# A change to a kernel

A Trainium2 kernel in raw Bass. Each change is traced through the code before it is run; then its result is given, and at the end why.

## The inputs

From the reference program:

~~~python
kernel_name = 'mk_conv_attn_hybrid_d2_conv_nchw384_r2_262ab9'
~~~

The reference program's inputs, by name, type and shape:

~~~text
x: float32 [32, 192, 32, 32]
L0_conv_w_qkv: float32 [576, 192]
L0_conv_b_qkv: float32 [576]
L0_conv_temperature: float32 [8, 1, 1]
L0_conv_w_proj: float32 [192, 192]
L0_conv_b_proj: float32 [192]
L1_attn_Wq: float32 [192, 192]
L1_attn_Wk: float32 [192, 192]
L1_attn_Wv: float32 [192, 192]
L1_ffn_W1: float32 [768, 192]
L1_ffn_b1: float32 [768]
L1_ffn_W2: float32 [192, 768]
L1_ffn_b2: float32 [192]
~~~

## The kernel

This version passes the check below. Parts that the changes do not touch are left out, as marked.

~~~python
from contextlib import ExitStack
import numpy as np
import concourse.bass as bass
from concourse import mybir
F32 = mybir.dt.float32
F16 = mybir.dt.float16
BF16 = mybir.dt.bfloat16
ALU = mybir.AluOpType
ACT = mybir.ActivationFunctionType
AX = mybir.AxisListType
RMAX = bass.bass_isa.ReduceOp.max
RADD = bass.bass_isa.ReduceOp.add
P = 128
C = 192
CH = C // 2
NTOK = 1024
TT = NTOK // P
XH = 8
XD = C // XH
NH = 6
D = C // NH
HID = 4 * C
MH = HID // P
NGROUPS = 5
LN_EPS = 1e-5
Q_EPS = 1e-5
QB = 128.0
NORM_EPS2 = 1e-24
MASKED = -1e30
WTOP = 16.0
UNITS = NH * TT
U2 = 2 * UNITS
K2 = U2 // 3
TILES = [(0, 7), (1, 6), (2, 5), (3, 4)]
AHEAD = 2
PV_AT, OT_AT, BACK_AT = (7, 9), (8, 10), (9, 11)
LAST_SLOT = 6 * (K2 // 2 - 1) + BACK_AT[1]
RING = 4
STACKS = 8 * 16
def qtile(n):
    return TILES[n // 6 % 4][n % 2]
def triple_of(n):
    return 2 * (n // 6) + n % 2
def unit_of(k, hh):
    return 6 * (k // 2) + k % 2 + 2 * hh
def triples_at(slot, at):
    return [k for k in range(K2) if 6 * (k // 2) + at[k % 2] == slot]
def transposed():
    out = []
    for slot in range(LAST_SLOT + 1):
        m = slot - AHEAD
        if 0 <= m < U2:
            out += [(slot, "p", m, c0, min(4, qtile(m) + 1 - c0)) for c0 in range(0, qtile(m) + 1, 4)]
        out += [(slot, "o", k, 0, 0) for k in triples_at(slot, BACK_AT)]
    return out
CHUNKS = transposed()
PT_PER = len(CHUNKS) // 2
assert len(CHUNKS) % 2 == 0
STEPS = ["xt0", "xt1", "xt2", "xt3", "g0", "g1", "wg0", "wg1", "na", "rb", "u", "mt", "t0", "t1", "t2", "t3",
         "z0", "z1", "z2", "z3", "qk0", "qk1", "qk2", "qk3", "qk4", "qk5", "v0", "v1", "v2", "v3"]
FREES = {"wg0": 2, "wg1": 2, "mt": 2}
XSOFT = 9
FRONT_STEPS = len(STEPS)
NEEDS = {"g0": "xt3", "wg0": "g1", "na": "wg1", "mt": "u", "t0": "mt", "qk0": "z3"}
def bank_of(step):
    return STEPS.index(step) % 2
def freed(step):
    i = STEPS.index(step)
    return sum(FREES.get(s, 1) for s in STEPS[i % 2:i + 1:2])
FRONT_FREES = [freed(STEPS[-2]), freed(STEPS[-1])]
assert FRONT_STEPS % 2 == 0
SLOTS = {"xt0": 0, "xt1": 1, "xt2": 2, "xt3": 3, "g0a": 4, "g0": 5, "g1a": 6, "g1": 7, "wg0": 9, "wg1": 10,
         "na": 11, "rb": 14, "u": 17, "mt": 18, "t0": 19, "t1": 20, "t2": 21, "t3": 22, "z0": 28, "z1": 29,
         "z2": 30, "z3": 31, "qk0": 32, "qk1": 33, "qk2": 34, "qk3": 35, "qk4": 36, "qk5": 37, "v0": 38, "v1": 39,
         "v2": 40, "v3": 41}
SMALL_SLOTS = {"norms": 12, "rdiag": 13, "logits": 15, "xexp": 16, "attn": 16.5, "ln_stats": 23, "ln_norm": 25}
def hybrid_kernel(nc, x, wa, wb, wv, wpt, bp, temp, w3, w1, b1, w2, b2, out):
    B = x.shape[0]
    GS = B // NGROUPS
    assert GS % 2 == 0 and B - NGROUPS * GS == 2
    ctx = ExitStack()
    with ctx:
        def sb(name, shape, dt=F32):
            return ctx.enter_context(nc.sbuf_tensor(name, shape, dt))
        def sem(name):
            return ctx.enter_context(nc.semaphore(name))
        ident = sb("ident", [P, P])
        ident16 = sb("ident16", [P, P], F16)
        identb = sb("identb", [P, P], BF16)
        causal = sb("causal", [P, P], BF16)
        ones = sb("ones", [CH + 1, CH])
        epst = sb("epst", [P, TT])
        halfneg = sb("halfneg", [P, TT])
        WT = sb("WT", [CH + 1, 2, 2 * C])
        WV = sb("WV", [CH, 2, C + 1])
        WPT = sb("WPT", [CH, 2, C])
        IADD = sb("IADD", [CH + 1, 2, C])
# ... lines 98 to 106 left out
        X = sb("X", [CH + 1, 2, NTOK])
        XT = sb("XT", [P, TT, C + 1])
        Z = XT[:, :, 0:C]
        zt = sb("zt", [P, 3, NTOK], F16)
        small = zt[:, :, :].rearrange("p a b -> p (a b)").bitcast(F32)
        G = small[0:CH + 1, 0:2 * (C + 1)].rearrange("p (a b) -> p a b", a=2)
        TK = small[0:CH + 1, 386:386 + 2 * C].rearrange("p (a b) -> p a b", a=2)
        U = small[0:CH, 770:770 + 2 * C].rearrange("p (a b) -> p a b", a=2)
        LOG = small[0:CH, 1154:1154 + 2 * CH].rearrange("p (a b) -> p a b", a=2)
        NK = sb("NK", [CH, 4])
        RD = sb("RD", [CH, 2, CH])
        ATT = RD
        MT = sb("MT", [CH + 1, 2, C])
        hi_z = sb("hi_z", [P, 3 * NTOK], F16)
        QKH = hi_z[:, :].rearrange("p (a b) -> p a b", a=3)
        zcat = hi_z[:, :].rearrange("p (a b) -> p a b", a=TT)
        PROD = hi_z[0:CH + 1, :].bitcast(F32)[:, 0:4 * C].rearrange("p (a b) -> p a b", a=2)
        T0 = sb("T0", [P, 2, TT, C])
        QS0 = sb("QS0", [P, NH, NTOK], F16)
        KS0 = sb("KS0", [P, NH, NTOK], F16)
        V0 = sb("V0", [P, TT, C])
        odd = sb("odd", [P, GS * 3 * NTOK if GS * 3 * NTOK > 18432 else 18432], F16)
        QS1 = odd[:, 0:6144].rearrange("p (a b) -> p a b", a=NH)
        KS1 = odd[:, 6144:12288].rearrange("p (a b) -> p a b", a=NH)
        QKL = odd[:, 12288:15360].rearrange("p (a b) -> p a b", a=3)
        V1 = odd[:, 15360:18432].bitcast(F32).rearrange("p (a b) -> p a b", a=TT)
        QS, KS, V = [QS0, QS1], [KS0, KS1], [V0, V1]
        Z2 = odd[:, 0:GS * 3 * NTOK].rearrange("p (b h j n) -> p b h j n", b=GS, h=2, j=3)
        Y2 = odd[:, 0:GS * 3 * NTOK].bitcast(F32).rearrange("p (b h n) -> p b h n", b=GS, h=2)
        T1 = sb("T1", [P, GS, TT, C])
        T1H = T1[:, :, :, :].rearrange("p b (h t) c -> p b h (t c)", h=2)
        work = sb("work", [P, 9216])
        PS = [work[:, 0:1024].rearrange("p (a b) -> p a b", a=2), work[:, 1024:3072].rearrange("p (a b) -> p a b", a=2)]
        PTS = [work[:, 3072:5120].rearrange("p (a b) -> p a b", a=RING),
               work[:, 5120:9216].rearrange("p (a b) -> p a b", a=RING)]
        H = work[:, 0:6144].rearrange("p (h m n) -> p h m n", h=2, m=MH)
        JUNK = work[:, 0:2048].rearrange("p (a b) -> p a b", a=4)
        OS = work[0:CH, 0:2048].rearrange("p (h c n) -> p h c n", h=2, c=2)
        OT = work[:, 2048:2048 + 2 * 4 * C].rearrange("p (h n) -> p h n", h=2)
# ... lines 146 to 148 left out
        stats = sb("stats", [P, TT, 6])
# ... lines 150 to 171 left out
        S = ctx.enter_context(nc.psum_tensor("S", [P, 2, 1024], F32))
        PT = [ctx.enter_context(nc.psum_tensor(f"PT{i}", [P, 512], F32)) for i in range(2)]
        OUT = ctx.enter_context(nc.psum_tensor("OUT", [P, 512], F32))
        FR = ctx.enter_context(nc.psum_tensor("FR", [P, 512], F32))
        FB = [FR[:, :], S[:, 0, 512:1024]]
        Y = [S[:, i // 2, 512 * (i % 2):512 * (i % 2) + 512] for i in range(4)]
        ZP = [FR[:, :], OUT[:, :]]
# ... lines 179 to 191 left out
        ln_step = sem("ln_step")
        rstd_made = sem("rstd_made")
        zlo_made = sem("zlo_made")
# ... lines 195 to 205 left out
        ln2_step = sem("ln2_step")
        rstd2_made = sem("rstd2_made")
        z2lo_made = sem("z2lo_made")
# ... lines 209 to 228 left out
        def groups(e, body, tail):
            with e.Fori(0, NGROUPS) as g:
                with e.Fori(0, GS // 2) as p:
                    body(e.snap(g * (GS // 2) + p), p)
                tail(g)
        LAST = NGROUPS * GS // 2
        def after(pair, u, per, n):
            return pair * (2 * per) + (u * per + n)
        def wait_freed(e, pair, u, step, less=0):
            b = bank_of(step)
            e.wait_ge(front_free[b], after(pair, u, FRONT_FREES[b], freed(step) - less))
        def of_pair(pair, per, n):
            return pair * per + n
        def fronts_at(slot, run, parts, fronts):
            for u in range(fronts):
                for name, at in parts:
                    if UNITS * u + int(at) == slot:
                        run(name, u)
        def by_act(i, chunk):
            return chunk[1] == "p" and chunk[3] > 0
        def pt_copy(eng, copy, pair, i):
            _, _, m, c0, k = CHUNKS[i]
            eng.wait_ge(pt_full[i % 2], of_pair(pair, PT_PER, i // 2 + 1))
            if m >= 2 * RING:
                eng.wait_ge(pv_made, of_pair(pair, K2, triple_of(m - 2 * RING) + 1))
            copy(PTS[m % 2][:, m // 2 % RING, P * c0:P * (c0 + k)], PT[i % 2][:, 0:P * k]).then_inc(pt_free[i % 2], 1)
        def chunks_at(slot):
            return [(i, c) for i, c in enumerate(CHUNKS) if c[0] == slot]
        def alone(e):
            e.sem_inc(passed, 1)
        block = ctx.enter_context(nc.Block())
        @block.sync
        def _(sp):
            for dst, src in ((WT[0:CH + 1, 0, :], wa), (WT[0:CH, 1, :], wb), (WV[:, :, :], wv), (WPT[:, :, :], wpt),
                             (tempc[:, :], temp), (W3f[:, :, :], w3), (W1f[:, :, :], w1), (B1[:, :], b1),
                             (W2f[:, :, :], w2), (B2[:, :], b2)):
                sp.dma_start(dst, src).then_inc(w_in, 16)
            sp.wait_ge(cst_made, 11)
            sp.dma_start(IADD[CH:CH + 1, 0, :], bp).then_inc(bias_in, 16)
            def load_x(b):
                sp.dma_start(X[0:CH, :, :], x[b].rearrange("(c p) n -> p c n", p=CH)).then_inc(x_in, 16)
            def front(pair, u, more):
                if more:
                    sp.wait_ge(front_full, after(pair, u, FRONT_STEPS, STEPS.index("t3") + 1))
                    load_x(pair * 2 + (u + 1))
                sp.wait_ge(qklo_made, after(pair, u, 6, 6))
                for grp in range(2):
                    for r, stack, srcs in ((grp, QS, (QKH, QKL, QKH, QKL)), (2 + grp, KS, (QKH, QKH, QKL, QKL))):
                        for part in range(4):
                            sp.dma_start(stack[u % 2][32 * part:32 * part + 32, 3 * grp:3 * grp + 3, :],
                                         srcs[part][32 * r:32 * r + 32, :, :]).then_inc(stacked[grp], 16)
            def store(b, hf, n):
                sp.wait_ge(os_made, n)
                sp.dma_start(out[b].rearrange("(c p) n -> p c n", p=CH)[:, :, 512 * hf:512 * hf + 512],
                             OS[:, hf, :, :]).then_inc(stored, 16)
# ... lines 284 to 286 left out
            def pair_body(pair, p):
                for u in range(2):
                    front(pair, u + 1, True)
            def group_tail(g):
                with sp.Fori(0, GS) as b:
                    for hf in range(2):
                        store(g * GS + b, hf, g * (2 * GS) + b * 2 + (hf + 1))
# ... lines 294 to 300 left out
        def _(pool):
# ... lines 302 to 320 left out
                               pattern=[[0, 2], [XD, CH // XD], [0, XD]], channel_multiplier=-1).then_inc(cst_made, 1)
            pool.tensor_copy(ident16[:, :], ident[:, :]).then_inc(cst_made, 1)
            pool.tensor_copy(identb[:, :], ident[:, :]).then_inc(cst_made, 1)
            pool.wait_ge(prep, 3)
            pool.partition_all_reduce(amax, sc[:, 33:36], P, RMAX).then_inc(prep_all, 1)
            pool.wait_ge(prep, 3 + 2 * NGROUPS)
            pool.partition_all_reduce(sc[:, 10:20], sc[:, 36:46], P, RADD).then_inc(prep_all, 1)
            pool.wait_ge(prep, 3 + 2 * NGROUPS + 3)
            pool.tensor_tensor(qkback, qkprod, half, ALU.pow).then_inc(prep_all, 1)
            def front(pair, u):
                pool.wait_ge(norm2_made, after(pair, u, 1, 1))
                pool.tensor_tensor(NK[:, :], NK[:, :], halfneg[0:CH, 0:4], ALU.pow).then_inc(rnorm_made, 1)
                pool.wait_ge(ln_step, after(pair, u, 25, 16))
                pool.tensor_tensor(rstd[:, :], mv[:, :, 1], epst[:, :], ALU.add).then_inc(rstd_made, 1)
                pool.wait_ge(rstd_made, after(pair, u, 2, 1))
                pool.tensor_tensor(rstd[:, :], rstd[:, :], halfneg[:, 0:TT], ALU.pow).then_inc(rstd_made, 1)
                pool.wait_ge(ln_step, after(pair, u, 25, 25))
                pool.tensor_tensor(zcat[:, :, C:2 * C], Z, zcat[:, :, 0:C], ALU.subtract).then_inc(zlo_made, 1)
            front(0, 0)
            def pair_body(pair, p):
                for u in range(2):
                    front(pair, u + 1)
            def group_tail(g):
                with pool.Fori(0, GS) as b:
                    ab = pool.snap(g * GS + b)
                    pool.wait_ge(ln2_step, ab * 25 + 16)
                    pool.tensor_tensor(rstd[:, :], mv[:, :, 1], epst[:, :], ALU.add).then_inc(rstd2_made, 1)
                    pool.wait_ge(rstd2_made, ab * 2 + 1)
                    pool.tensor_tensor(rstd[:, :], rstd[:, :], halfneg[:, 0:TT], ALU.pow).then_inc(rstd2_made, 1)
                    pool.wait_ge(ln2_step, ab * 25 + 25)
                    pool.tensor_tensor(zcat[:, :, C:2 * C], Z, zcat[:, :, 0:C], ALU.subtract).then_inc(z2lo_made, 1)
                pool.wait_ge(max1_step, (g + 1) * (GS * 14 + 1))
                alone(pool)
                pool.partition_all_reduce(gam1, run1, P, RMAX).then_inc(gam1_made, 1)
                pool.wait_ge(max2_step, (g + 1) * (GS * 2 + 1))
                alone(pool)
                pool.partition_all_reduce(gam2, run2, P, RMAX).then_inc(gam2_made, 1)
            groups(pool, pair_body, group_tail)
            front(LAST, 1)
        @block.tensor
        def _(pe):
            mm = nc.tensor.matmul
            tr = nc.tensor.transpose
# ... lines 364 to 366 left out
            def front_part(name, pair, u):
                FR = FB[bank_of({"g0a": "g0", "g1a": "g1"}.get(name, name))]
                if name not in ("g0", "g1"):
                    step = {"g0a": "g0", "g1a": "g1"}.get(name, name)
                    i = STEPS.index(step)
                    if i >= 2:
                        wait_freed(pe, pair, u, STEPS[i - 2])
                    elif u or not isinstance(pair, int):
                        wait_freed(pe, pair, u - 1, STEPS[i - 2])
                    if step in NEEDS:
                        wait_freed(pe, pair, u, NEEDS[step])
                if name.startswith("xt"):
                    k = int(name[2:])
                    if k == 0:
                        pe.wait_ge(x_in, after(pair, u, 16, 16))
                    for t in range(2):
                        cols = slice((2 * k + t) * P, (2 * k + t + 1) * P)
                        o = t * (C + 1)
                        tr(FR[:, o:o + CH + 1], X[0:CH + 1, 0, cols], ident[0:CH + 1, 0:CH + 1])
                        last = tr(FR[:, o + CH + 1:o + C + 1], X[0:CH, 1, cols], ident[0:CH, 0:CH])
                elif name in ("g0a", "g0", "g1a", "g1"):
                    c0, m = (0, CH + 1) if name[1] == "0" else (CH + 1, CH)
                    o = 0
                    for t in (range(0, 4) if name.endswith("a") else range(4, 8)):
                        last = mm(FR[0:m, o:o + C + 1], XT[:, t, c0:c0 + m], XT[:, t, :],
                                  start=(t == 0), stop=(t == TT - 1))
                    if name.endswith("a"):
                        return
                elif name in ("wg0", "wg1"):
                    c0, m = (0, CH + 1) if name == "wg0" else (CH + 1, CH)
                    mm(FR[0:m, 0:2 * C], G[0:CH + 1, 0, c0:c0 + m], WT[0:CH + 1, 0, :], start=True, stop=False)
                    last = mm(FR[0:m, 0:2 * C], G[0:CH, 1, c0:c0 + m], WT[0:CH, 1, :], start=False, stop=True)
                elif name == "na":
                    for j in range(4):
                        for c, m in ((0, CH + 1), (1, CH)):
                            mm(FR[0:CH, C + j:C + j + 1], PROD[0:m, c, CH * j:CH * j + CH], ones[0:m, 0:1],
                               start=(c == 0), stop=(c == 1))
                    for j in range(2):
                        for c, m in ((0, CH + 1), (1, CH)):
                            last = mm(FR[0:CH, 256 + CH * j:256 + CH * j + CH], WT[0:m, c, CH * j:CH * j + CH],
                                      TK[0:m, c, CH * j:CH * j + CH], start=(c == 0), stop=(c == 1))
                elif name == "rb":
                    pe.wait_ge(xsoft, after(pair, u, XSOFT, 2))
                    last = mm(FR[0:CH, 0:C], ones[0:CH, :], RD[:, :, :].rearrange("p a b -> p (a b)"),
                              start=True, stop=True)
                elif name == "u":
                    pe.wait_ge(xsoft, after(pair, u, XSOFT, XSOFT))
                    for j in range(2):
                        last = mm(FR[0:CH, C * j:C * j + C], ATT[:, j, :], WPT[:, j, :], start=True, stop=True)
                elif name == "mt":
                    for c, c0, m in ((0, 0, CH + 1), (1, CH + 1, CH)):
                        for j in range(2):
                            last = mm(FR[0:m, C * c:C * c + C], WV[:, j, c0:c0 + m], U[:, j, :],
                                      start=(j == 0), stop=(j == 1))
                elif name[0] == "t":
                    k = int(name[1:])
                    for t in range(2):
                        cols = slice((2 * k + t) * P, (2 * k + t + 1) * P)
                        mm(FR[:, C * t:C * t + C], X[0:CH + 1, 0, cols], MT[0:CH + 1, 0, :], start=True, stop=False)
                        last = mm(FR[:, C * t:C * t + C], X[0:CH, 1, cols], MT[0:CH, 1, :], start=False, stop=True)
                elif name[0] == "z":
                    k = int(name[1:])
                    if k == 0:
                        pe.wait_ge(zlo_made, after(pair, u, 1, 1))
                    last = turn_z(FR, k)
                elif name.startswith("qk"):
                    i = int(name[2:])
                    m, hf = i // 2, i % 2
                    for j in range(3):
                        for w in (W3h, W3l):
                            last = mm(FR, w[:, j, P * m:P * m + P], zt[:, j, 512 * hf:512 * hf + 512],
                                      start=(j == 0 and w is W3h), stop=(j == 2 and w is W3l))
                else:
                    k = int(name[1:])
                    for t in range(2):
                        for j in range(3):
# ... lines 443 to 447 left out
            def turn_z(bank, k):
                v = bank.bitcast(F16).rearrange("p (j n) -> p j n", j=4)
                for t in range(2):
                    for j in range(3):
                        last = tr(v[:, j, P * t:P * t + P], zcat[:, 2 * k + t, P * j:P * j + P], ident16[:, :])
                return last
            pe.sem_inc(ot_full, 1)
            for name in SLOTS:
                front_part(name, 0, 0)
            def attention(pair, fronts):
                for n in range(LAST_SLOT + 1):
                    if n < U2:
                        u, h, qt = n // UNITS, 3 * (n % UNITS // 24) + n % 6 // 2, qtile(n)
                        if n % 24 == 0:
                            pe.wait_ge(stacked[n % UNITS // 24], after(pair, u, STACKS, STACKS))
                        if n >= 2:
                            pe.wait_ge(exp_made, of_pair(pair, U2, n - 1))
                        q = QS[u][:, h, P * qt:P * qt + P]
                        w = P * (qt + 1)
                        for c0 in range(0, w, 512):
                            mm(S[:, n % 2, c0:min(w, c0 + 512)], q, KS[u][:, h, c0:min(w, c0 + 512)],
                               start=True, stop=c0 + 512 < w)
                        mm(S[:, n % 2, w - P:w], identb[:, :], causal[:, :], start=False,
                           stop=True).then_inc(scores_full, 1)
                    for i, (_, kind, m, c0, k) in chunks_at(n):
                        bank = PT[i % 2]
                        if kind == "p" and c0 == 0:
                            pe.wait_ge(exp_made, of_pair(pair, U2, m + 1))
                        if kind == "p":
                            if i >= 2:
                                pe.wait_ge(pt_free[i % 2], of_pair(pair, PT_PER, i // 2))
                            for j in range(c0, c0 + k):
                                last = tr(bank[:, P * (j - c0):P * (j - c0) + P], PS[m % 2][:, m // 2 % 2, P * j:P * j + P],
                                          ident[:, :])
                            last.then_inc(pt_full[i % 2], 1)
                    for k in triples_at(n, PV_AT):
                        u, grp, qt = k // (K2 // 2), k % (K2 // 2) // 8, qtile(unit_of(k, 0))
                        done = [i for i, c in enumerate(CHUNKS) if c[1] == "p" and c[2] <= unit_of(k, 2)]
                        for b in range(2):
                            pe.wait_ge(pt_free[b], of_pair(pair, PT_PER, max(i for i in done if i % 2 == b) // 2 + 1))
                        if k % (K2 // 2) == 0:
                            for step in STEPS[-2:]:
                                wait_freed(pe, pair, u, step)
                        if k:
                            pe.wait_ge(oT_made, of_pair(pair, K2, k))
                        for j in range(qt + 1):
                            for hh in range(3):
                                h = 3 * grp + hh
                                last = mm(OUT[32 * hh:32 * hh + 32, 0:P],
                                          V[u][:, j, D * h:D * h + D], PTS[k % 2][:, unit_of(k, hh) // 2 % RING, P * j:P * j + P],
                                          start=(j == 0), stop=(j == qt), tile_position=(0, 32 * hh))
                        last.then_inc(pv_made, 1)
                    for i, (_, kind, k, _, _) in chunks_at(n):
                        if kind == "o":
                            pe.wait_ge(pt_free[i % 2], of_pair(pair, PT_PER, i // 2))
                            pe.wait_ge(oT_made, of_pair(pair, K2, k + 1))
                            tr(PT[i % 2][:, 0:CH], oT[:, k % 2, :], ident[0:CH, 0:CH]).then_inc(pt_full[i % 2], 1)
                    fronts_at(n, lambda name, u: front_part(name, pair, u + 1), SLOTS.items(), fronts)
            def ffn1(rhs, bank, i):
                for j in range(3):
                    last = mm(bank, W1b[:, j, P * (i % 6):P * (i % 6) + P], rhs[:, j, :],
                              start=(j == 0), stop=(j == 2))
                return last
            def turn_out(src, hf):
                for c in range(2):
                    for t in range(4):
                        o = 512 * c + P * t
                        last = tr(S[0:CH, hf, o:o + P], src(t, c), ident[:, :])
                return last
            def pair_body(pair, p):
                attention(pair, 2)
            def group_tail(g):
                nb = g + 1
                pe.wait_ge(t1_step, nb * (GS * UNITS))
                for i in range(2):
                    pe.wait_ge(front_free[i], nb * (GS * FRONT_FREES[i]) + FRONT_FREES[i])
                for st in stacked:
                    pe.wait_ge(st, nb * (GS * STACKS) + STACKS)
                alone(pe)
                with pe.Fori(0, GS) as b:
                    ab = pe.snap(g * GS + b)
                    pe.wait_ge(z2lo_made, ab + 1)
                    for k in range(4):
                        if k >= 2:
                            pe.wait_ge(z2t_made, ab * 4 + (k - 1))
                        turn_z(ZP[k % 2], k).then_inc(z2t_full, 1)
                    for i in range(12):
                        if i % 6 == 0:
                            pe.wait_ge(z2t_made, ab * 4 + (2 + 2 * (i // 6)))
                        if i >= 4:
                            pe.wait_ge(abs_made, ab * 12 + (i - 3))
                        ffn1(Z2[:, b, i // 6], Y[i % 4], i).then_inc(y1_full, 1)
                pe.wait_ge(abs_made, nb * (GS * 12))
                alone(pe)
                with pe.Fori(0, GS) as b:
                    ab = pe.snap(g * GS + b)
                    for i in range(12):
                        if i >= 4:
                            pe.wait_ge(clip_made, ab * 12 + (i - 3))
                        ffn1(Z2[:, b, i // 6], Y[i % 4], i).then_inc(y_full, 1)
                    for tp in range(4):
                        hf = tp // 2
                        pe.wait_ge(gelu_made, ab * 12 + 6 * (hf + 1))
                        if tp >= 2:
                            pe.wait_ge(y2_made, ab * 4 + (tp - 1))
                        for t in range(2):
                            o = P * (2 * (tp % 2) + t)
                            for m in range(MH):
                                last = mm(PT[tp % 2][:, C * t:C * t + C], H[:, hf, m, o:o + P], W2b[:, m, :],
                                          start=(m == 0), stop=(m == MH - 1))
                        last.then_inc(y2_full, 1)
                with pe.Fori(0, GS) as b:
                    ab = pe.snap(g * GS + b)
                    for hf in range(2):
                        pe.wait_ge(o_step, ab * 4 + (2 * hf + 2))
                        if hf == 1:
                            pe.wait_ge(os_made, ab * 2 + 1)
                        turn_out(lambda t, c: OT[:, hf, C * t + CH * c:C * t + CH * c + CH], hf).then_inc(ot_full, 1)
                pe.wait_ge(os_made, nb * (2 * GS))
            groups(pe, pair_body, group_tail)
            attention(LAST, 1)
            pe.wait_ge(t1_step, UNITS * B)
            for u in range(2):
                for hf in range(2):
                    if u:
                        pe.wait_ge(os_made, 4 * LAST + hf + 1)
                    turn_out(lambda t, c: T1[:, u, 4 * hf + t, CH * c:CH * c + CH], hf).then_inc(ot_full, 1)
        @block.scalar
        def _(act):
            A = nc.scalar.activation
            act.wait_ge(w_ready, 1)
            def front_part(name, pair, u):
                f = u % 2
                FR = FB[bank_of(name)] if name in STEPS else None
                if name in ("g0a", "g1a", "na", "rb"):
                    return
                if name == "xexp":
                    act.wait_ge(xsoft, after(pair, u, XSOFT, 6))
                    for j in range(2):
                        A(ATT[:, j, :], LOG[:, j, :], ACT.Exp, bias=xmax[:, j:j + 1],
                          accum_out=xsum[:, j:j + 1]).then_inc(xexp_made, 1)
                    return
                if name not in STEPS or name == "mt":
                    return
                act.wait_ge(front_full, after(pair, u, FRONT_STEPS, STEPS.index(name) + 1))
                if name.startswith("xt"):
                    k = int(name[2:])
                    o = A(XT[:, 2 * k:2 * k + 2, :], FR[:, 0:2 * (C + 1)].rearrange("p (t c) -> p t c", t=2), ACT.Copy)
                elif name in ("g0", "g1"):
                    c, m = int(name[1]), CH + 1 - int(name[1])
                    o = A(G[0:m, c, :], FR[0:m, 0:C + 1], ACT.Copy)
                elif name in ("wg0", "wg1"):
                    c, m = int(name[2]), CH + 1 - int(name[2])
                    wait_freed(act, pair, u, name, 1)
                    o = A(TK[0:m, c, :], FR[0:m, C:2 * C], ACT.Copy)
                elif name == "u":
                    o = A(U[:, :, :], FR[0:CH, 0:2 * C].rearrange("p (a b) -> p a b", a=2), ACT.Copy)
                elif name[0] == "t":
                    k = int(name[1:])
                    o = A(T0[:, f, 2 * k:2 * k + 2, :], FR[:, 0:2 * C].rearrange("p (a b) -> p a b", a=2), ACT.Copy)
                elif name[0] == "z":
                    k = int(name[1:])
                    v = FR.bitcast(F16).rearrange("p (j n) -> p j n", j=4)
                    o = A(zt[:, :, 256 * k:256 * k + 256], v[:, 0:3, :], ACT.Copy)
                elif name.startswith("qk"):
                    i = int(name[2:])
                    A(QKH[:, i // 2, 512 * (i % 2):512 * (i % 2) + 512], FR, ACT.Copy,
                      scale=qkback).then_inc(qkhi_made, 1)
                    return
                else:
                    k = int(name[1:])
                    o = A(V[f][:, 2 * k:2 * k + 2, :], FR[:, 0:2 * C].rearrange("p (a b) -> p a b", a=2), ACT.Copy,
                          scale=vback)
                o.then_inc(front_free[bank_of(name)], 1)
# ... lines 622 to 625 left out
            def attention(pair, fronts):
                for n in range(LAST_SLOT + 1):
                    for k in triples_at(n, OT_AT):
                        act.wait_ge(pv_made, of_pair(pair, K2, k + 1))
                        if k >= 2:
                            act.wait_ge(t1_step, of_pair(pair, 3 * K2, 3 * (k - 2) + 2))
                        A(oT[:, k % 2, :], OUT[0:CH, 0:P], ACT.Copy).then_inc(oT_made, 1)
                    if n < U2:
                        act.wait_ge(max_made, of_pair(pair, U2, n + 1))
                        if n >= 4:
                            i = max(i for i, c in enumerate(CHUNKS) if c[1] == "p" and c[2] == n - 4)
                            act.wait_ge(pt_full[i % 2], of_pair(pair, PT_PER, i // 2 + 1))
                        w = P * (qtile(n) + 1)
                        A(PS[n % 2][:, n // 2 % 2, 0:w], S[:, n % 2, 0:w], ACT.Exp, bias=nmax[:, n:n + 1],
                          accum_out=rowsum[:, n:n + 1]).then_inc(exp_made, 1)
                    for i, c in chunks_at(n):
                        if by_act(i, c):
                            pt_copy(act, lambda o, x: A(o, x, ACT.Copy), pair, i)
                    fronts_at(n, lambda name, u: front_part(name, pair, u + 1), order, fronts)
            def put_out(hf, full):
                act.wait_ge(ot_full, full)
                A(OS[:, hf, :, :], S[0:CH, hf, :].rearrange("p (c n) -> p c n", c=2), ACT.Copy).then_inc(os_made, 1)
            def pair_body(pair, p):
                attention(pair, 2)
            def group_tail(g):
                with act.Fori(0, GS) as b:
                    ab = act.snap(g * GS + b)
                    for i in range(12):
                        act.wait_ge(y1_full, ab * 12 + (i + 1))
                        if i >= 4:
                            act.wait_ge(max1_step, ab * 14 + g + (i - 3 + 1))
                        A(JUNK[:, i % 4, :], Y[i % 4], ACT.Abs, bias=B1[:, i % 6:i % 6 + 1]).then_inc(abs_made, 1)
                act.wait_ge(quant1_step, (g + 1) * 7)
                with act.Fori(0, GS) as b:
                    ab = act.snap(g * GS + b)
                    for i in range(12):
                        act.wait_ge(clip_made, ab * 12 + (i + 1))
                        h = H[:, i // 6, i % 6, :]
                        A(h, h, ACT.Gelu, bias=rb1[:, i % 6:i % 6 + 1], scale=r1).then_inc(gelu_made, 1)
                with act.Fori(0, GS) as b:
                    ab = act.snap(g * GS + b)
                    for hf in range(2):
                        if hf == 0:
                            act.wait_ge(stored, ab * 32 + 16)
                        put_out(hf, ab * 2 + (hf + 2))
                act.wait_ge(stored, (g + 1) * (GS * 32) + 16)
# ... lines 672 to 678 left out
        def _(dve):
# ... lines 680 to 682 left out
            kinds = (qk[:, :, :, 0, :], qk[:, :, :, 1, :], W3f[:, :, 2 * C:3 * C])
            for i, w in enumerate(kinds):
                v.tensor_reduce(sc[:, 33 + i:34 + i], w, AX.XY if i == 2 else AX.XYZ, ALU.max,
                                apply_absolute_value=True).then_inc(prep, 1)
            g1 = HID // NGROUPS
# ... lines 688 to 693 left out
            def link(ins):
                chain[0] += 1
                ins.then_inc(prep, 1)
                dve.wait_ge(prep, chain[0])
# ... lines 698 to 707 left out
            link(v.tensor_scalar(vback, amax[:, 2:3], 1.0 / WTOP, None, ALU.mult))
            for i, w in enumerate(kinds):
                link(v.tensor_scalar(w, w, wscale[:, i:i + 1], None, ALU.mult))
            link(v.tensor_copy(W3h[:, :, :], W3f[:, :, :]))
            link(v.tensor_tensor(W3l[:, :, :], W3f[:, :, :], W3h[:, :, :], ALU.subtract))
            dve.wait_ge(prep_all, 2)
            link(v.tensor_scalar(sum1, sum1, 1.0 / (2 * g1 * C), None, ALU.mult))
            link(v.tensor_scalar(sum2, sum2, 1.0 / (g2 * HID), None, ALU.mult))
            link(v.memset(W1b[:, :, :], 0.0))
            link(v.memset(W2b[:, :, :], 0.0))
            for wf, wc, wbin, gs, means in ((W1f, W1c, W1b, g1, sum1), (W2f, W2c, W2b, g2, sum2)):
                for g in range(NGROUPS):
                    cols = slice(gs * g, gs * g + gs)
                    link(v.tensor_scalar(wc[:, :, cols], wf[:, :, cols], means[:, g:g + 1], None, ALU.is_lt))
                    link(v.scalar_tensor_tensor(out=wbin[:, :, cols], in0=wf[:, :, cols], scalar=means[:, g:g + 1],
                                                in1=wc[:, :, cols], op0=ALU.is_gt, op1=ALU.subtract))
            dve.wait_ge(prep_all, 3)
            dve.wait_ge(cst_made, 14)
            dve.wait_ge(bias_in, 16)
            v.memset(X[CH:CH + 1, 0, :], 1.0).then_inc(w_ready, 1)
            def layer_norm(src, step, step_base, rs_sem, rs_value, part):
                if part == "stats":
                    for t in range(TT):
                        v.bn_stats(stats[:, t, :], src(t)).then_inc(step, 1)
                    for t in range(TT):
                        dve.wait_ge(step, step_base + (t + 1))
                        alone(dve)
                        v.bn_aggr(mv[:, t, :], stats[:, t, :]).then_inc(step, 1)
                else:
                    dve.wait_ge(rs_sem, rs_value)
                    for t in range(TT):
                        v.tensor_scalar(Z[:, t, :], src(t), mv[:, t, 0:1], rstd[:, t:t + 1], ALU.subtract,
                                        ALU.mult).then_inc(step, 1)
                    dve.wait_ge(step, step_base + 24)
                    v.tensor_copy(zcat[:, :, 0:C], Z).then_inc(step, 1)
            def front_part(name, pair, u):
                f = u % 2
                step = {"norms": "na", "logits": "rb"}.get(name, name)
                FR, free = (FB[bank_of(step)], front_free[bank_of(step)]) if step in STEPS else (None, None)
                if name in ("wg0", "wg1"):
                    c, m = int(name[2]), CH + 1 - int(name[2])
                    if name == "wg0" and u:
                        for st in stacked:
                            dve.wait_ge(st, after(pair, u, STACKS, 0))
                    dve.wait_ge(front_full, after(pair, u, FRONT_STEPS, STEPS.index(name) + 1))
                    v.tensor_tensor(PROD[0:m, c, :], FR[0:m, 0:2 * C], WT[0:m, c, :], ALU.mult).then_inc(free, 1)
                elif name == "norms":
                    dve.wait_ge(front_full, after(pair, u, FRONT_STEPS, STEPS.index("na") + 1))
                    v.tensor_scalar(NK[:, :], FR[0:CH, C:C + 4], NORM_EPS2, None, ALU.max).then_inc(norm2_made, 1)
                    v.tensor_copy(LOG, FR[0:CH, 256:256 + C].rearrange("p (a b) -> p a b", a=2)).then_inc(free, 1)
                elif name == "rdiag":
                    dve.wait_ge(rnorm_made, after(pair, u, 1, 1))
                    v.tensor_tensor(RD[:, :, :], ident[0:CH, 0:CH].unsqueeze(1).broadcast_to([CH, 2, CH]),
                                    NK[:, 2:4].unsqueeze(2).broadcast_to([CH, 2, CH]), ALU.mult).then_inc(xsoft, 1)
                    v.tensor_tensor(rqt, NK[:, 0:2], tempc[:, :], ALU.mult).then_inc(xsoft, 1)
                elif name == "logits":
                    dve.wait_ge(front_full, after(pair, u, FRONT_STEPS, STEPS.index("rb") + 1))
                    dve.wait_ge(xsoft, after(pair, u, XSOFT, 2))
                    for j in range(2):
                        v.scalar_tensor_tensor(out=LOG[:, j, :], in0=LOG[:, j, :], scalar=rqt[:, j:j + 1],
                                               in1=FR[0:CH, CH * j:CH * j + CH],
                                               op0=ALU.mult, op1=ALU.mult).then_inc(xsoft, 1)
                    dve.wait_ge(xsoft, after(pair, u, XSOFT, 4))
                    v.tensor_tensor(LOG, LOG, blockmask[:, :, :], ALU.add).then_inc(xsoft, 1)
                    dve.wait_ge(xsoft, after(pair, u, XSOFT, 5))
                    dve.sem_inc(free, 1)
                    v.tensor_reduce(xmax, LOG, AX.X, ALU.max, negate=True).then_inc(xsoft, 1)
                elif name == "attn":
                    dve.wait_ge(xexp_made, after(pair, u, 2, 2))
                    v.reciprocal(xrec, xsum).then_inc(xsoft, 1)
                    dve.wait_ge(xsoft, after(pair, u, XSOFT, 7))
                    for j in range(2):
                        v.tensor_scalar(ATT[:, j, :], ATT[:, j, :], xrec[:, j:j + 1], None,
                                        ALU.mult).then_inc(xsoft, 1)
                elif name == "mt":
                    dve.wait_ge(front_full, after(pair, u, FRONT_STEPS, STEPS.index("mt") + 1))
                    for c in range(2):
                        m = CH + 1 - c
                        v.tensor_tensor(MT[0:m, c, :], FR[0:m, C * c:C * c + C], IADD[0:m, c, :],
                                        ALU.add).then_inc(free, 1)
                elif name in ("ln_stats", "ln_norm"):
                    if name == "ln_stats":
                        wait_freed(dve, pair, u, "t2")
                        wait_freed(dve, pair, u, "t3")
                    layer_norm(lambda t: T0[:, f, t, :], ln_step, after(pair, u, 25, 0), rstd_made,
                               after(pair, u, 2, 2), name[3:])
                elif name.startswith("qk"):
                    i = int(name[2:])
                    dve.wait_ge(qkhi_made, after(pair, u, 6, i + 1))
                    cols = slice(512 * (i % 2), 512 * (i % 2) + 512)
                    v.scalar_tensor_tensor(out=QKL[:, i // 2, cols], in0=FR, scalar=qkback,
                                           in1=QKH[:, i // 2, cols], op0=ALU.mult,
                                           op1=ALU.subtract).then_inc(qklo_made, 1)
                    dve.wait_ge(qklo_made, after(pair, u, 6, i + 1))
                    dve.sem_inc(free, 1)
            order = list(SLOTS.items()) + [a for a in SMALL_SLOTS.items() if a[0] != "xexp"]
            order.sort(key=lambda a: a[1])
            for name, _ in order:
                front_part(name, 0, 0)
            later = sorted([(name, at + name.startswith("qk")) for name, at in order], key=lambda a: a[1])
            def add_to_t1(pair, slot, i, k):
                base = of_pair(pair, 3 * K2, 3 * k)
                dve.wait_ge(pt_full[i % 2], of_pair(pair, PT_PER, i // 2 + 1))
                v.reciprocal(rsum3, rowsum[:, unit_of(k, 0):unit_of(k, 2) + 1:2]).then_inc(t1_step, 1)
                dve.wait_ge(t1_step, base + 1)
                v.tensor_tensor(fin[:, :].rearrange("p (h d) -> p h d", h=3),
                                PT[i % 2][:, 0:CH].rearrange("p (h d) -> p h d", h=3),
                                rsum3[:, 0:3].unsqueeze(2).broadcast_to([P, 3, D]), ALU.mult).then_inc(t1_step, 1)
                dve.wait_ge(t1_step, base + 2)
                dve.sem_inc(pt_free[i % 2], 1)
                u, qt, grp = k // (K2 // 2), qtile(unit_of(k, 0)), k % (K2 // 2) // 8
                cols = slice(CH * grp, CH * grp + CH)
                v.tensor_tensor(T1[:, slot + u, qt, cols], fin[:, :], T0[:, u, qt, cols], ALU.add).then_inc(t1_step, 1)
            def attention(pair, fronts, slot):
                for n in range(LAST_SLOT + 2):
                    if n < U2:
                        dve.wait_ge(scores_full, of_pair(pair, U2, n + 1))
                        v.tensor_reduce(nmax[:, n:n + 1], S[:, n % 2, 0:P * (qtile(n) + 1)], AX.X, ALU.max,
                                        negate=True).then_inc(max_made, 1)
                    for i, c in chunks_at(n - 1):
                        if c[1] == "o":
                            add_to_t1(pair, slot, i, c[2])
                    for i, c in chunks_at(n):
                        if c[1] == "p" and not by_act(i, c):
                            pt_copy(dve, v.tensor_copy, pair, i)
                    fronts_at(n, lambda name, u: front_part(name, pair, u + 1), later, fronts)
            def pair_body(pair, p):
                attention(pair, 2, p * 2)
            def group_tail(g):
                nb = g + 1
                for st in stacked:
                    dve.wait_ge(st, nb * (GS * STACKS) + STACKS)
                v.memset(run1, 0.0).then_inc(max1_step, 1)
                with dve.Fori(0, GS) as b:
                    ab = dve.snap(g * GS + b)
                    for part in ("stats", "norm"):
                        layer_norm(lambda t: T1[:, b, t, :], ln2_step, ab * 25, rstd2_made, ab * 2 + 2, part)
                    for k in range(4):
                        dve.wait_ge(z2t_full, ab * 4 + (k + 1))
                        zv = ZP[k % 2].bitcast(F16).rearrange("p (j n) -> p j n", j=4)
                        v.tensor_scalar(Z2[:, b, k // 2, :, 256 * (k % 2):256 * (k % 2) + 256], zv[:, 0:3, :], 1.0,
                                        None, ALU.mult).then_inc(z2t_made, 1)
                    base = ab * 14 + (g + 1)
                    for i in range(12):
                        dve.wait_ge(abs_made, ab * 12 + (i + 1))
                        v.tensor_reduce(gm[:, i:i + 1], JUNK[:, i % 4, :], AX.X, ALU.max).then_inc(max1_step, 1)
                    dve.wait_ge(max1_step, base + 12)
                    v.tensor_reduce(gm[:, 12:13], gm[:, 0:12], AX.X, ALU.max).then_inc(max1_step, 1)
                    dve.wait_ge(max1_step, base + 13)
# ... lines 857 to 866 left out
                v.tensor_scalar(clip_hi, B1[:, :], -1.0, c1, ALU.mult, ALU.add).then_inc(quant1_step, 1)
                v.tensor_scalar(clip_lo, B1[:, :], -1.0, c1, ALU.mult, ALU.subtract).then_inc(quant1_step, 1)
                v.tensor_scalar(rb1, B1[:, :], r1, None, ALU.mult).then_inc(quant1_step, 1)
                dve.wait_ge(quant1_step, q0 + 7)
# ... lines 871 to 911 left out
def kernel(x, L0_conv_w_qkv, L0_conv_b_qkv, L0_conv_temperature, L0_conv_w_proj, L0_conv_b_proj, L1_attn_Wq,
# ... lines 913 to 918 left out
    B = x.shape[0]
# ... lines 920 to 939 left out
    args = [nc.dram_tensor(k, a.shape, F32, kind="ExternalInput").ap() for k, a in arrays.items()]
    out = nc.dram_tensor("out_y", (B, C, NTOK), F32, kind="ExternalOutput").ap()
# ... lines 942 to 945 left out
~~~

## The check

Each version is built for the chip and then run in the instruction-level simulator with its race detector on. The run must end, and the outputs must be finite and agree with the reference within bounds. A version can fail by a data race, a semaphore race, a deadlock, NaN or inf, wrong values, a read of memory that it has not written, or a refusal by the build. The simulator fills memory that was never written with NaN and refuses most reads of bytes that still belong to an earlier tile.

## Change 1, to the kernel above

~~~diff
--- before.py
+++ after.py
@@ -32,8 +32,8 @@
 U2 = 2 * UNITS
 K2 = U2 // 3
 TILES = [(0, 7), (1, 6), (2, 5), (3, 4)]
-AHEAD = 2
-PV_AT, OT_AT, BACK_AT = (7, 9), (8, 10), (9, 11)
+AHEAD = 3
+PV_AT, OT_AT, BACK_AT = (8, 11), (9, 12), (11, 13)
 LAST_SLOT = 6 * (K2 // 2 - 1) + BACK_AT[1]
 RING = 4
 STACKS = 8 * 16
@@ -59,6 +59,7 @@
 STEPS = ["xt0", "xt1", "xt2", "xt3", "g0", "g1", "wg0", "wg1", "na", "rb", "u", "mt", "t0", "t1", "t2", "t3",
          "z0", "z1", "z2", "z3", "qk0", "qk1", "qk2", "qk3", "qk4", "qk5", "v0", "v1", "v2", "v3"]
 FREES = {"wg0": 2, "wg1": 2, "mt": 2}
+LN_PER = 26
 XSOFT = 9
 FRONT_STEPS = len(STEPS)
 NEEDS = {"g0": "xt3", "wg0": "g1", "na": "wg1", "mt": "u", "t0": "mt", "qk0": "z3"}
@@ -73,7 +74,8 @@
          "na": 11, "rb": 14, "u": 17, "mt": 18, "t0": 19, "t1": 20, "t2": 21, "t3": 22, "z0": 28, "z1": 29,
          "z2": 30, "z3": 31, "qk0": 32, "qk1": 33, "qk2": 34, "qk3": 35, "qk4": 36, "qk5": 37, "v0": 38, "v1": 39,
          "v2": 40, "v3": 41}
-SMALL_SLOTS = {"norms": 12, "rdiag": 13, "logits": 15, "xexp": 16, "attn": 16.5, "ln_stats": 23, "ln_norm": 25}
+SMALL_SLOTS = {"norms": 12, "rdiag": 13, "logits": 15, "xexp": 16, "attn": 16.5, "ln_stats0": 21, "ln_stats1": 23,
+               "ln_norm0": 25, "ln_norm1": 26, "ln_round0": 26.5, "ln_round1": 27}
 def hybrid_kernel(nc, x, wa, wb, wv, wpt, bp, temp, w3, w1, b1, w2, b2, out):
     B = x.shape[0]
     GS = B // NGROUPS
@@ -330,12 +332,15 @@
             def front(pair, u):
                 pool.wait_ge(norm2_made, after(pair, u, 1, 1))
                 pool.tensor_tensor(NK[:, :], NK[:, :], halfneg[0:CH, 0:4], ALU.pow).then_inc(rnorm_made, 1)
-                pool.wait_ge(ln_step, after(pair, u, 25, 16))
+                pool.wait_ge(ln_step, after(pair, u, LN_PER, 16))
                 pool.tensor_tensor(rstd[:, :], mv[:, :, 1], epst[:, :], ALU.add).then_inc(rstd_made, 1)
                 pool.wait_ge(rstd_made, after(pair, u, 2, 1))
                 pool.tensor_tensor(rstd[:, :], rstd[:, :], halfneg[:, 0:TT], ALU.pow).then_inc(rstd_made, 1)
-                pool.wait_ge(ln_step, after(pair, u, 25, 25))
-                pool.tensor_tensor(zcat[:, :, C:2 * C], Z, zcat[:, :, 0:C], ALU.subtract).then_inc(zlo_made, 1)
+                for hf in range(2):
+                    pool.wait_ge(ln_step, after(pair, u, LN_PER, 25 + hf))
+                    ts = slice(4 * hf, 4 * hf + 4)
+                    pool.tensor_tensor(zcat[:, ts, C:2 * C], Z[:, ts, :], zcat[:, ts, 0:C],
+                                       ALU.subtract).then_inc(zlo_made, 1)
             front(0, 0)
             def pair_body(pair, p):
                 for u in range(2):
@@ -343,12 +348,15 @@
             def group_tail(g):
                 with pool.Fori(0, GS) as b:
                     ab = pool.snap(g * GS + b)
-                    pool.wait_ge(ln2_step, ab * 25 + 16)
+                    pool.wait_ge(ln2_step, ab * LN_PER + 16)
                     pool.tensor_tensor(rstd[:, :], mv[:, :, 1], epst[:, :], ALU.add).then_inc(rstd2_made, 1)
                     pool.wait_ge(rstd2_made, ab * 2 + 1)
                     pool.tensor_tensor(rstd[:, :], rstd[:, :], halfneg[:, 0:TT], ALU.pow).then_inc(rstd2_made, 1)
-                    pool.wait_ge(ln2_step, ab * 25 + 25)
-                    pool.tensor_tensor(zcat[:, :, C:2 * C], Z, zcat[:, :, 0:C], ALU.subtract).then_inc(z2lo_made, 1)
+                    for hf in range(2):
+                        pool.wait_ge(ln2_step, ab * LN_PER + (25 + hf))
+                        ts = slice(4 * hf, 4 * hf + 4)
+                        pool.tensor_tensor(zcat[:, ts, C:2 * C], Z[:, ts, :], zcat[:, ts, 0:C],
+                                           ALU.subtract).then_inc(z2lo_made, 1)
                 pool.wait_ge(max1_step, (g + 1) * (GS * 14 + 1))
                 alone(pool)
                 pool.partition_all_reduce(gam1, run1, P, RMAX).then_inc(gam1_made, 1)
@@ -426,8 +434,8 @@
                         last = mm(FR[:, C * t:C * t + C], X[0:CH, 1, cols], MT[0:CH, 1, :], start=False, stop=True)
                 elif name[0] == "z":
                     k = int(name[1:])
-                    if k == 0:
-                        pe.wait_ge(zlo_made, after(pair, u, 1, 1))
+                    if k % 2 == 0:
+                        pe.wait_ge(zlo_made, after(pair, u, 2, k // 2 + 1))
                     last = turn_z(FR, k)
                 elif name.startswith("qk"):
                     i = int(name[2:])
@@ -526,8 +534,9 @@
                 alone(pe)
                 with pe.Fori(0, GS) as b:
                     ab = pe.snap(g * GS + b)
-                    pe.wait_ge(z2lo_made, ab + 1)
                     for k in range(4):
+                        if k % 2 == 0:
+                            pe.wait_ge(z2lo_made, ab * 2 + (k // 2 + 1))
                         if k >= 2:
                             pe.wait_ge(z2t_made, ab * 4 + (k - 1))
                         turn_z(ZP[k % 2], k).then_inc(z2t_full, 1)
@@ -725,21 +734,23 @@
             dve.wait_ge(cst_made, 14)
             dve.wait_ge(bias_in, 16)
             v.memset(X[CH:CH + 1, 0, :], 1.0).then_inc(w_ready, 1)
-            def layer_norm(src, step, step_base, rs_sem, rs_value, part):
+            def layer_norm(src, step, step_base, rs_sem, rs_value, part, tiles=range(TT)):
                 if part == "stats":
-                    for t in range(TT):
+                    for t in tiles:
                         v.bn_stats(stats[:, t, :], src(t)).then_inc(step, 1)
-                    for t in range(TT):
-                        dve.wait_ge(step, step_base + (t + 1))
+                    for i, t in enumerate(tiles):
+                        dve.wait_ge(step, step_base + (2 * tiles[0] + i + 1))
                         alone(dve)
                         v.bn_aggr(mv[:, t, :], stats[:, t, :]).then_inc(step, 1)
-                else:
+                elif part == "norm":
                     dve.wait_ge(rs_sem, rs_value)
-                    for t in range(TT):
+                    for t in tiles:
                         v.tensor_scalar(Z[:, t, :], src(t), mv[:, t, 0:1], rstd[:, t:t + 1], ALU.subtract,
                                         ALU.mult).then_inc(step, 1)
-                    dve.wait_ge(step, step_base + 24)
-                    v.tensor_copy(zcat[:, :, 0:C], Z).then_inc(step, 1)
+                else:
+                    dve.wait_ge(step, step_base + 16 + tiles[-1] + 1)
+                    ts = slice(tiles[0], tiles[-1] + 1)
+                    v.tensor_copy(zcat[:, ts, 0:C], Z[:, ts, :]).then_inc(step, 1)
             def front_part(name, pair, u):
                 f = u % 2
                 step = {"norms": "na", "logits": "rb"}.get(name, name)
@@ -785,12 +796,13 @@
                         m = CH + 1 - c
                         v.tensor_tensor(MT[0:m, c, :], FR[0:m, C * c:C * c + C], IADD[0:m, c, :],
                                         ALU.add).then_inc(free, 1)
-                elif name in ("ln_stats", "ln_norm"):
-                    if name == "ln_stats":
-                        wait_freed(dve, pair, u, "t2")
-                        wait_freed(dve, pair, u, "t3")
-                    layer_norm(lambda t: T0[:, f, t, :], ln_step, after(pair, u, 25, 0), rstd_made,
-                               after(pair, u, 2, 2), name[3:])
+                elif name.startswith("ln"):
+                    tiles = range(4, 8) if name.endswith("1") else range(4)
+                    if name.startswith("ln_stats"):
+                        for t in tiles[0] // 2, tiles[2] // 2:
+                            wait_freed(dve, pair, u, f"t{t}")
+                    layer_norm(lambda t: T0[:, f, t, :], ln_step, after(pair, u, LN_PER, 0), rstd_made,
+                               after(pair, u, 2, 2), name[3:].rstrip("01"), tiles)
                 elif name.startswith("qk"):
                     i = int(name[2:])
                     dve.wait_ge(qkhi_made, after(pair, u, 6, i + 1))
@@ -824,12 +836,12 @@
                         dve.wait_ge(scores_full, of_pair(pair, U2, n + 1))
                         v.tensor_reduce(nmax[:, n:n + 1], S[:, n % 2, 0:P * (qtile(n) + 1)], AX.X, ALU.max,
                                         negate=True).then_inc(max_made, 1)
-                    for i, c in chunks_at(n - 1):
-                        if c[1] == "o":
-                            add_to_t1(pair, slot, i, c[2])
                     for i, c in chunks_at(n):
                         if c[1] == "p" and not by_act(i, c):
                             pt_copy(dve, v.tensor_copy, pair, i)
+                    for i, c in chunks_at(n):
+                        if c[1] == "o":
+                            add_to_t1(pair, slot, i, c[2])
                     fronts_at(n, lambda name, u: front_part(name, pair, u + 1), later, fronts)
             def pair_body(pair, p):
                 attention(pair, 2, p * 2)
@@ -840,8 +852,8 @@
                 v.memset(run1, 0.0).then_inc(max1_step, 1)
                 with dve.Fori(0, GS) as b:
                     ab = dve.snap(g * GS + b)
-                    for part in ("stats", "norm"):
-                        layer_norm(lambda t: T1[:, b, t, :], ln2_step, ab * 25, rstd2_made, ab * 2 + 2, part)
+                    for part, tiles in (("stats", range(8)), ("norm", range(8)), ("round", range(4)), ("round", range(4, 8))):
+                        layer_norm(lambda t: T1[:, b, t, :], ln2_step, ab * LN_PER, rstd2_made, ab * 2 + 2, part, tiles)
                     for k in range(4):
                         dve.wait_ge(z2t_full, ab * 4 + (k + 1))
                         zv = ZP[k % 2].bitcast(F16).rearrange("p (j n) -> p j n", j=4)
~~~

### Trace

1. Hunks in order.
 - AHEAD goes 2→3, PV_AT becomes (8,11), OT_AT (9,12), BACK_AT (11,13). This touches PS, PTS, PT0/PT1, OUT, oT, exp_made, pt_full, pt_free, pv_made, oT_made, t1_step.
 - LN_PER = 26 is new.
 - SMALL_SLOTS: ln_stats and ln_norm are split into halves, and ln_round0/1 are added.
 - Pool front: ln_step bases use 26, and the zcat low half is written in two parts with two zlo_made increments.
 - Pool tail: the same for ln2_step and z2lo_made.
 - PE front z: waits on zlo_made at k = 0 and 2. PE tail: the same on z2lo_made.
 - layer_norm: takes tiles, and gains a "round" part.
 - DVE front_part: the ln names.
 - DVE attention: PT copies come before add_to_t1, which now runs in slot n rather than n+1.
 - DVE tail: four layer_norm calls.

2. Chunk table. U2 = 96, K2 = 32, LAST_SLOT = 6·15+13 = 103. Half of the units have qtile 0–3 (1 chunk) and half 4–7 (2 chunks), so there are 48+96 = 144 "p" chunks plus 32 "o" = 176. This is even, PT_PER = 88, and the assert holds. The last p is unit 95 at slot 98; the last two chunks are the o's at 101 and 103, one per PT bank.

3. PS ring. ACT exp n overwrites the slot of unit n-4. Unit n-4 is transposed at PE slot n-1. Is the overwrite ordered? `if n >= 4` waits pt_full for the last p chunk of n-4, and the TensorE page of the Trainium skill states that matmuls complete in program order, so the first chunk is covered too. Can it deadlock? PE slot n-1 needs exp_made n-2 (unit n-3) for scores and exp of unit n-4 for the transposes, neither of which is exp n. Its pt_free waits concern chunks i-2, copied at slot n-2 or earlier, or by DVE after max n-1. No cycle.

4. PTS ring. Unit m waits pv_made for triple_of(m-8). m=8: triple 0, PV at slot 8, copy at slot 11. m=9: triple 1, PV at 11, copy at 12. m=14: triple 2, PV at 14, copy at 17. m=15: triple 3, PV at 17, copy at 18. m=95: unit 87, triple 29, PV at 84+11 = 95, copy at 98. Each PV precedes the copy that needs it. PV k=1 needs pt_free for units ≤5, copied by slot 8; k=2 needs units ≤10, transposed in slot 13. Ring depth 4 suffices, since copies wait.

5. OUT and oT. PV k waits oT_made ≥ k: k=1 at 11 after OT 0 at 9; k=2 at 14 after OT 1 at 12. OT k≥2 waits t1_step 3(k-2)+2: k=2 at 15 needs triple 0's multiply, DVE slot 11; k=3 at 18 needs triple 1, slot 13. The transpose of oT[:, k%2] precedes that multiply through pt_full. OUT is reread only after oT_made. Closed.

6. Shared slot 11: PE issues p(8), then PV 1, then o(0). DVE does max 11, copies p(8), then add_to_t1 for o(0). CHUNKS lists p before o within a slot, so bank order agrees. At slots 11 and 13 m is 8 and 10, both even, one chunk each. Does DVE block PE? o(0) waits pt_free i//2 for chunk i-2, from slot 10, whose copy may be on ACT after exp 10; nothing there needs DVE beyond max 10. Slot 17 (PV 3 and o 2) needs oT_made 3, ACT slot 15. No cycle. pt_free has two incrementing engines, but transposes of i+2 wait for the release of i, so the increments form a chain per bank.

7. Inside add_to_t1: the multiply waits base+1, which includes the previous triple's T1 add, so fin is safe; rsum3 was consumed by base+2. rowsum is complete through exp_made→transposes→copies→PV→oT→pt_full. Extending by two slots: T0[:,0] is last read by k=15 at slot 55, while t0 of the second front is slot 67; ACT's OT k=18 (slot 63) waits t1_step 50, beyond triple 15's 48. V0 is last read at slot 53, rewritten from 86.

8. Pair boundary. PE skips pt_free for i<2. Both last chunks are o's, whose multiply DVE awaits before it runs max 0 of the next pair; slot-3 transposes depend on exp 0, hence max 0. In DVE, slot LAST_SLOT+1 is empty of chunks. The tail's t1_step nb·GS·48 matches 96 per pair. Closed.

9. LN counts. stats0: 4 + 4 = 8; stats1: up to 16; norms: 24; rounds: 25, 26. The stats1 wait is base + 2·4+i+1 = 9..12, matching its bn_stats. round0 waits base+16+3+1 = 20, round1 base+24. Norm1 (slot 26) is issued before round0 (26.5, int 26); could the later norm increments satisfy 20 early? All come from DVE, which the skill states is strict FIFO, so 20 means the first four norms. In the tail, stats over 8 waits base+1..8 and the sum is again 26.

10. Stats inputs. tiles range(4) gives t0,t1 and range(4,8) gives t2,t3; `wait_freed` covers each. Slots 21 and 23 follow 20 and 22. Names: "stats0".rstrip("01") is "stats"; "logits" does not start with "ln". Pool at ln_step 16 sees all aggregates, since those are increments 5–8 and 13–16.

11. Rounding split. Pool at 25 reads Z tiles 0–3 and zcat[0:4,0:C]; DVE meanwhile writes zcat[4:8,0:C], disjoint. At 26 the other half. PE z0/z1 read tiles 0–3 after zlo 1; z2/z3 read 4–7 after zlo 2; after(pair,u,2,·) agrees with two increments per front. qk needs z3, so the next front's XT and hi_z writes stay behind both Pool reads. PROD was consumed by na, whose front_full DVE awaited in norms; QKH reads by DMA are covered by the stacked wait at wg0.

12. Tail. z2lo counts ab·2+1 and ab·2+2. The next b's Z and zcat writes follow DVE's wait for z2t_full ab·4+4, and PE issued that after z2lo 2. PE's k=2 also waits z2t_made for k=0, supplied by DVE without circularity. Pool and DVE operands are unchanged in kind, only sliced along the free dimension. Other readers of ln2_step or z2lo_made in lines left out cannot be checked.

13. Forecast. No fault was found. The riskiest access is exp n over PS of unit n-4, now transposed only one slot earlier; the pt_full wait under `if n >= 4` closes it. The split zcat is closed by the 25+hf waits and the two zlo_made waits. A pass is expected.

Verdict before the run: it passes the check (chance of passing: 90 in 100).

### Result

The version passed the check.

## Why change 1 passed

A near version deadlocked:

~~~text
DeadlockException: Deadlock detected!
simulate(): machine quiescent with 8 timeline(s) still parked — deadlock:
  Core 0: ACT waits for DVE, DVE waits for PE, PE waits for ACT.
  The program has branches, so an instruction said to be still to come may never run.
  Core 0: ACT is stuck at I-5735 (EventSemaphore, just before kernel.py:639): max_made (Sem122) is 13 and must be >= 14. DVE I-7735 (TensorReduce, kernel.py:825) adds 1 on each pass of its loop, and DVE is stuck in that loop at I-7864; 191 more instructions would add to it.
[cut]
~~~

From that version to this one (the hunks that bear on the fault; 9 others are left out):

~~~diff
--- before.py
+++ after.py
@@ -33,6 +33,6 @@
 K2 = U2 // 3
 TILES = [(0, 7), (1, 6), (2, 5), (3, 4)]
-AHEAD = 2
-PV_AT, OT_AT, BACK_AT = (6, 9), (8, 10), (10, 12)
+AHEAD = 3
+PV_AT, OT_AT, BACK_AT = (8, 11), (9, 12), (11, 13)
 LAST_SLOT = 6 * (K2 // 2 - 1) + BACK_AT[1]
 RING = 4
@@ -826,9 +838,9 @@
                                         negate=True).then_inc(max_made, 1)
                     for i, c in chunks_at(n):
+                        if c[1] == "p" and not by_act(i, c):
+                            pt_copy(dve, v.tensor_copy, pair, i)
+                    for i, c in chunks_at(n):
                         if c[1] == "o":
                             add_to_t1(pair, slot, i, c[2])
-                    for i, c in chunks_at(n):
-                        if c[1] == "p" and not by_act(i, c):
-                            pt_copy(dve, v.tensor_copy, pair, i)
                     fronts_at(n, lambda name, u: front_part(name, pair, u + 1), later, fronts)
             def pair_body(pair, p):
~~~

The easiest place to break is PE's wait, before each PV, for copies that DVE makes. PE issues a slot as transposes, PV, then the "o" transpose. PV waits `pt_free` for every "p" chunk up to `unit_of(k, 2)`, and `by_act` leaves chunks with c0 = 0 to DVE.

In the near version, slot 12 holds p(10), PV 2 and o(1). PV 2 needs unit 10 copied, but DVE, after max 12, ran `add_to_t1` first and waited `pt_full` for o(1), which PE issues only after PV 2. DVE therefore never reached the copy or max 13. ACT reads 13 and needs 14, which fits exactly. "PE waits for ACT" likely arises because ACT also increments `pt_free`; the message does not print PE's wait.

Here `AHEAD = 3` with `PV_AT` (8, 11) puts PV 2 at slot 14, after p(10) in slot 13. PV 1 and o(0) share slot 11, yet PV 1 needs only units up to 5, transposed by slot 8. PV 3 and o(2) share slot 17, and unit 11 was transposed in slot 14. DVE also now copies "p" chunks before `add_to_t1`. Either change alone appears to break this cycle (not run). The rule comes from the code: an in-order engine must not wait on work queued behind its own unmade copy.

On a chip. No chip run of this version is shown, and a pass in the simulator leaves that open.

The trace in hindsight. The forecast was right. Steps 4 and 6 decided it: "k=2 needs units ≤10, transposed in slot 13", with PV 2 at 14, and DVE copying p before add_to_t1. Together they close the near version's cycle, though step 13 ranked the PS overwrite as riskiest.

One clause is false. Step 3 says chunk i-2 may be copied "by DVE after max n-1"; no slot holds more than two chunks, so at PE slot n-1 chunk i-2 belongs to slot n-2 or earlier, and where DVE copies it, it does so before max n-1. The conclusion stands.

The pass settles the open doubt in step 12 about unseen readers of `ln2_step` and `z2lo_made` for the simulated run only.

To carry over. When slot offsets of a software pipeline across in-order engines move, list for each slot what each engine waits for, and check that a consumer such as PV never needs a copy which its engine queues behind a wait on work the consumer's engine issues later.
